# A change to a kernel

A Trainium2 kernel in raw Bass. Each change is traced through the code before it is run; then its result is given, and at the end why.

## The inputs

From the reference program:

~~~python
kernel_name = 'mk_cond_resid_d1_seqx_r4_ac04f9'
~~~

The reference program's inputs, by name, type and shape:

~~~text
x: float32 [32, 64, 1024]
cond_512: float32 [32, 128]
L0_cond_weights: float32 [4, 64, 64, 3]
L0_cond_biases: float32 [4, 64]
L0_cond_mod_w: float32 [4, 64, 128]
L0_cond_mod_b: float32 [4, 64]
~~~

## The kernel

This version passes the check below. Parts that the changes do not touch are left out, as marked.

~~~python
from contextlib import ExitStack
import concourse.bass as bass
from concourse import mybir
F32 = mybir.dt.float32
ACT = mybir.ActivationFunctionType
ALU = mybir.AluOpType
AX_X = mybir.AxisListType.X
P = 128
BLUR = (1, 3, 3, 1)
BLURS = (1, 6, 15, 20, 15, 6, 1)
V_A0, V_B0, V_E1, V_E2, V_D3, V_SB1, V_SB2, NVEC = range(8)
W_S0, W_D3, W_C, W_E2, W_A0, NPV = range(6)
def modulated_conv_kernel(nc, x, cond, weights, biases, mod_w, mod_b, out):
    B, C, L = x.shape
    LAYERS, _, _, K = weights.shape
    STYLE = cond.shape[1]
    PAIRS = B // 2
    SCALE2 = 1.0 / (C * K * K)
    SCALE = float(SCALE2 ** 0.5)
    EPS = 1e-8
    BP = B + 2
    NR, NF, NH = 3, 5, 7
    EDGE = 3
    XW = L + 6
    NO, NE = 259, 260
    NM, NQ = 256, 128
    BASE = 506
    NX, NO_T, NW = 4, 7, 3
    ctx = ExitStack()
    with ctx:
        def sb(name, shape, dt=F32):
            return ctx.enter_context(nc.sbuf_tensor(name, shape, dt))
        def ps(name, shape):
            return ctx.enter_context(nc.psum_tensor(name, shape, F32))
        def sem(name):
            return ctx.enter_context(nc.semaphore(name))
        def bufs(make, name, n, *a):
            return [make(f"{name}{s}", *a) for s in range(n)]
# ... lines 39 to 47 left out
        style = sb("style", [P, LAYERS, B])
# ... lines 49 to 60 left out
        cid1 = sb("cid1", [C, 8, C])
        coef = sb("coef", [C, len(BLUR), 1])
        prod = sb("prod", [C, K, len(BLUR), C])
        F_st = sb("F_st", [P, NF, C])
        V_st = sb("V_st", [P, K, C])
        G_mv = sb("G_mv", [P, K, C])
        w0T = sb("w0T", [P, K, C])
        w2T = sb("w2T", [P, K, C])
# ... lines 69 to 71 left out
        z_st = sb("z_st", [P, 3, P])
        o_st = sb("o_st", [P, 3, C])
        xe = sb("xe", [C, 2, B, 8])
        xse = sb("xse", [C, 2, B, 8])
        x0e = sb("x0e", [P, 2, B, 7])
        ye = sb("ye", [P, 2, B, 6])
        ze = sb("ze", [P, 2, B, 5])
        yc = sb("yc", [P, B])
        zc = sb("zc", [P, B])
        oc = sb("oc", [P, B])
        oe = sb("oe", [C, B, 2, EDGE])
        oep = sb("oep", [P, PAIRS, 2, EDGE])
        xin = bufs(sb, "xin", NX, [P, XW])
        w0s = bufs(sb, "w0s", 2, [P, K, C])
        u = bufs(sb, "u", 2, [P, 2, 3, 260])
        uu = bufs(sb, "uu", 2, [P, 2, 2, NQ + 1])
        A_sb = sb("A_sb", [P, K + 1, C])
        R_sb = bufs(sb, "R_sb", 2, [P, NR, C])
        Hw = bufs(sb, "Hw", NW, [P, 2, NH + 5, C])
        t_sb = bufs(sb, "t_sb", 2, [P, 2, NQ])
        s_sb = bufs(sb, "s_sb", 2, [P, 2, NM])
        z_sb = bufs(sb, "z_sb", 2, [P, L])
        r_sb = sb("r_sb", [P, 2, 2, NM])
        ot = bufs(sb, "ot", NO_T, [P, L])
        p_m2 = ps("p_m2", [P, 2, 512])
        p_m13 = ps("p_m13", [P, 2, 2, 256])
        p_lo = ps("p_lo", [P, 2, 512])
        p_le = ps("p_le", [P, 2, 512])
        p_R, p_H, p_Ho = p_lo, p_le[:, 0], p_le[:, 1]
# ... lines 101 to 104 left out
        w_loaded = sem("w_loaded")
# ... lines 106 to 108 left out
        e_loaded = sem("e_loaded")
# ... lines 110 to 113 left out
        blur_step = sem("blur_step")
        copied = {n: sem(f"copied_{n}") for n in ("styleT", "wsumT", "w0T", "G_mv", "V_st", "F_st", "w2T", "o_st")}
        made = {n: sem(f"made_{n}") for n in ("cid", "bias", "wsum", "style2", "dt", "s0", "e2", "e1", "a0", "vec", "y_st", "z_st",
                                              "zc", "xse", "x0e", "ye", "ze", "yc", "c", "oe", "oep")}
        dve_step = sem("dve_step")
        act_step = sem("act_step")
        sqrt_done = sem("sqrt_done")
# ... lines 121 to 123 left out
        uo_made = sem("uo_made")
        ud_made = sem("ud_made")
        uu_made = sem("uu_made")
        A_made = sem("A_made")
        R_done = sem("R_done")
        R_evac = sem("R_evac")
        H_done = sem("H_done")
        H_evac = sem("H_evac")
        H_added = sem("H_added")
        H_sums1 = sem("H_sums1")
        H_sums = sem("H_sums")
        H_placed = bufs(sem, "H_placed", NW)
        H_crossed = sem("H_crossed")
        m2_done = sem("m2_done")
        m13_done = sem("m13_done")
        t_made = sem("t_made")
        s_made = sem("s_made")
        r_made = sem("r_made")
        z_made = sem("z_made")
        out_made = sem("out_made")
        edge_put = sem("edge_put")
        stored = bufs(sem, "stored", NO_T)
        def wait(eng, s, value):
            if value > 0:
                eng.wait_ge(s, value)
        def placed(p):
            return p // NW + (p % NW > 0)
        def col(v, n):
            return vec[:, v, n:n + 1]
        def pcol(v, p):
            return pvec[:, v, p:p + 1]
        block = ctx.enter_context(nc.Block())
        @block.gpsimd
        def _(pool):
# ... lines 158 to 161 left out
            for t in (z_st, xe, x0e, ye, ze, y_st):
                pool.memset(t[:], 0.0).then_inc(zeroed, 1)
            for j, v in enumerate(BLUR):
                pool.memset(coef[:, j], v / 4).then_inc(coef_made, 1)
            pool.wait_ge(made["s0"], 1)
            pool.wait_ge(e_loaded, 32)
            for side in range(2):
                pool.tensor_tensor(xse[:, side], xe[:, side],
                                   style[0:C, 0, :].unsqueeze(2).to_broadcast([C, B, 8]), ALU.mult)\
                    .then_inc(made["xse"], 1)
            pool.wait_ge(zeroed, 7)
            pool.wait_ge(copied["w2T"], 1)
            for dst, src in ((z_st[C:P, 0, 0:C], w2T[C:P, 0]), (z_st[0:C, 1, 0:C], w2T[0:C, 1]),
                             (z_st[0:C, 1, C:P], w2T[0:C, 0]), (z_st[C:P, 1, 0:C], w2T[C:P, 2]),
                             (z_st[C:P, 1, C:P], w2T[C:P, 1]), (z_st[0:C, 2, C:P], w2T[0:C, 2])):
                pool.tensor_copy(dst, src).then_inc(made["z_st"], 1)
            pool.wait_ge(t_made, 1)
            pool.wait_ge(w_loaded, 16)
            pool.wait_ge(coef_made, len(BLUR))
            n = len(BLUR)
            for k in range(K):
                pool.tensor_tensor(prod[:, k], wn[:, 1, :, k].unsqueeze(1).to_broadcast([C, n, C]),
                                   coef[:].to_broadcast([C, n, C]), ALU.mult).then_inc(blur_step, 1)
            for k in range(K):
                pool.wait_ge(blur_step, K + k)
                pool.tensor_tensor(y_st[0:C, k:k + n], y_st[0:C, k:k + n], prod[:, k], ALU.add).then_inc(blur_step, 1)
            pool.wait_ge(blur_step, 2 * K)
            pool.tensor_copy(y_st[C:P, 4:6], y_st[0:C, 2:4]).then_inc(made["y_st"], 1)
            pool.wait_ge(made["oep"], 2)
            for p in range(PAIRS):
                wait(pool, stored[p % NO_T], 16 * (p // NO_T))
                ends = ot[p % NO_T][:]
                ends = bass.AP(ends.tensor, ends.offset, [list(ends.ap[0]), [L - EDGE, 2], [1, EDGE]])
                pool.tensor_copy(ends, oep[:, p]).then_inc(edge_put, 1)
        @block.sync
        def _(sp):
            sp.dma_start(mwn[:], mod_w.rearrange("(t l) c s -> (l c) t s", t=2)).then_inc(mw_loaded, 16)
            sp.dma_start(wn[:], weights.rearrange("l o i k -> o l i k")).then_inc(w_loaded, 16)
            def load(p):
                wait(sp, le_done, p - NX + 1)
                wait(sp, out_made, p - NX + 1)
                sp.dma_start(xin[p % NX][:, 1:1 + L], x[2 * p:2 * p + 2].rearrange("a c l -> (a c) l"))\
                    .then_inc(x_loaded[p % NX], 16)
            def place_H(p):
                w = Hw[p % NW]
                sp.wait_ge(H_sums, 2 * (p + 1))
                sp.wait_ge(H_evac, p + 1)
                sp.dma_start(w[C:P, 1], w[0:C, 0]).then_inc(H_placed[p % NW], 16)
                sp.dma_start(w[0:C, 1], w[C:P, 0]).then_inc(H_placed[p % NW], 16)
            def store(p):
                if p < PAIRS - 1:
                    sp.wait_ge(out_made, p + 1)
                else:
                    sp.wait_ge(z_made, 2 * PAIRS)
                sp.wait_ge(edge_put, p + 1)
                sp.dma_start(out[2 * p:2 * p + 2].rearrange("a c l -> (a c) l"), ot[p % NO_T][:])\
                    .then_inc(stored[p % NO_T], 16)
            sp.wait_ge(padded, NX)
            for p in range(4):
                load(p)
            sp.wait_ge(zeroed, 3)
            sp.dma_start(xe[:, 0, :, 1:8], x[:, :, 0:7].rearrange("b c n -> c b n")).then_inc(e_loaded, 16)
            sp.dma_start(xe[:, 1, :, 0:7], x[:, :, L - 7:L].rearrange("b c n -> c b n")).then_inc(e_loaded, 16)
            place_H(1)
            for p in range(PAIRS):
                if p + 2 < PAIRS:
                    place_H(p + 2)
                if p + 4 < PAIRS:
                    load(p + 4)
                store(p)
            for s in range(NO_T):
                sp.wait_ge(stored[s], 16 * len(range(s, PAIRS, NO_T)))
        @block.tensor
        def _(pe):
            def taps_transposed(l, bank, c0):
                for k in range(K):
                    for h in range(2):
# ... lines 239 to 289 left out
            def layer0(p, bank, n, first, done):
                for k in range(K):
                    for s in range(2):
                        rows = slice(s * C, (s + 1) * C)
                        for h in range(2):
                            i0 = h * BASE + first + k
                            ins = pe.matmul(bank[h * C:(h + 1) * C, s, 0:n], w0s[p % 2][rows, k, :],
                                            xin[p % NX][rows, i0:i0 + 2 * n - 1:2], start=(k == 0),
                                            stop=(k == K - 1), skip_group_check=True)
                ins.then_inc(done, 1)
            def layer0_odd(p):
                pe.wait_ge(w0s_made, p + 1)
                pe.wait_ge(x_loaded[p % NX], 16 * (p // NX + 1))
                wait(pe, uo_made, p)
                if p > 0:
                    pe.wait_ge(R_evac, 2 * (p + 1))
                layer0(p, p_lo, NO, 1, lo_done)
            def layer0_even(p):
                wait(pe, ud_made, p)
                wait(pe, H_evac, min(p + 1, PAIRS))
                wait(pe, H_sums, 2 * min(p + 1, PAIRS))
                layer0(p, p_le, NE, 0, le_done)
            def compose_R(p):
                pe.wait_ge(A_made, p + 1)
                wait(pe, R_evac, 2 * p)
                pe.wait_ge(uo_made, max(p, 1))
                for b, (even, odd) in enumerate(((((0, 2), 0), ((1,), 0)),
                                                 (((1,), 1), ((0, 2), 0)),
                                                 (((0, 2), 1), ((1, 3), 1)))):
                    for s in range(2):
                        rows = slice(s * C, (s + 1) * C)
                        for h, (blocks, to) in enumerate((even, odd)):
                            ins = pe.matmul(p_R[h * C:(h + 1) * C, s, to * C:(to + len(blocks)) * C], V_st[rows, K - 1 - b, :],
                                            A_sb[rows, blocks[0]:blocks[-1] + 1:2, :], start=(b == 0),
                                            stop=(b == K - 1), skip_group_check=True)
                ins.then_inc(R_done, 1)
            def compose_H(p):
                wait(pe, H_evac, p)
                wait(pe, H_sums, 2 * p)
                pe.wait_ge(R_evac, 2 * (p + 1))
                pe.wait_ge(ud_made, max(p, 1))
                for c in range(NF):
                    for s in range(2):
                        ins = pe.matmul(p_H[s * C:(s + 1) * C, c * C:(c + NR) * C], F_st[0:C, c, :],
                                        R_sb[s][0:C, 0:NR].rearrange("p a c -> p (a c)"), start=(c == 0),
                                        stop=(c == NF - 1), skip_group_check=True)
                        if c < NF - 1:
                            pe.matmul(p_Ho[s * C:(s + 1) * C, (c + 1) * C:(c + NR) * C], F_st[C:P, c, :],
                                      R_sb[s][C:P, 0:NR - 1].rearrange("p a c -> p (a c)"), start=(c == 0),
                                      stop=(c == NF - 2), skip_group_check=True)
                ins.then_inc(H_done, 1)
            def tap(p, h, s, blk):
                return Hw[p % NW][h * C:(h + 1) * C, 0 if h == s else 1, blk, :]
            def product(p, bank, j, blocks):
                for k, blk in enumerate(blocks):
                    for s in range(2):
                        for h in range(2):
                            ins = pe.matmul(bank(h)[s * C:(s + 1) * C], tap(p, h, s, blk),
                                            u[p % 2][h * C:(h + 1) * C, s, j, k:k + NM], start=(k == 0),
                                            stop=(k == len(blocks) - 1), skip_group_check=True)
                return ins
            def product_2(p):
                if p == 0:
                    pe.wait_ge(H_crossed, 2)
                else:
                    pe.wait_ge(H_placed[p % NW], 32 * placed(p))
                pe.wait_ge(uo_made, p + 1)
                wait(pe, s_made, 2 * p)
                def part(c, blocks, moving):
                    for k, blk in enumerate(blocks):
                        for s in range(2):
                            for h in range(2):
                                ins = pe.matmul(p_m2[s * C:(s + 1) * C, h, c * NQ:(c + 1) * NQ], tap(p, h, s, blk),
                                                moving(s, slice(h * C, (h + 1) * C), k), start=(k == 0),
                                                stop=(k == len(blocks) - 1), skip_group_check=True)
                    return ins
                part(0, (10, 11), lambda s, rows, k: u[p % 2][rows, s, 1, 2 * k + 1:2 * k + 2 * NQ:2])
                pe.wait_ge(uu_made, p + 1)
                part(1, (7, 9), lambda s, rows, k: uu[p % 2][rows, s, 0, k:k + NQ])
                part(2, (8, 0), lambda s, rows, k: uu[p % 2][rows, s, 1, k:k + NQ]).then_inc(m2_done, 1)
            def product_1(p):
                pe.wait_ge(ud_made, p + 1)
                wait(pe, z_made, 2 * p)
                product(p, lambda h: p_m13[:, h, 0, 0:NM], 0, (6, 4, 2, 0))
            def product_3(p):
                product(p, lambda h: p_m13[:, h, 1, 0:NM], 2, (5, 3, 1)).then_inc(m13_done, 1)
            layer0_odd(0)
            layer0(0, p_le, NE, 0, le_done)
            pe.wait_ge(copied["V_st"], 1)
            compose_R(0)
            pe.wait_ge(made["cid"], 1)
# ... lines 381 to 425 left out
            def edge_z():
                pe.wait_ge(made["ye"], 1)
                for k in range(3):
                    ins = pe.matmul(p_e[:, 0:2 * B * 4], z_st[:, k, :], ye[:, :, :, k:k + 4],
                                    start=(k == 0), stop=(k == 2))
                ins.then_inc(put["ze"], 1)
            def edge_out():
                pe.wait_ge(made["ze"], 1)
                for k in range(3):
                    for side in range(2):
                        ins = pe.matmul(p_e[side * C:(side + 1) * C, 0:B * EDGE], o_st[:, k, :],
                                        ze[:, side, :, k:k + EDGE], start=(k == 0), stop=(k == 2),
                                        skip_group_check=True)
                ins.then_inc(put["oe"], 1)
            for p in range(PAIRS):
# ... lines 441 to 462 left out
                    edge_out()
                if p + 2 < PAIRS:
                    compose_H(p + 2)
                product_3(p)
                if p == 1:
                    edge_z()
        @block.scalar
        def _(act):
            def copy(o, a, signal=act_step):
                act.activation(o, a, ACT.Copy).then_inc(signal, 1)
            act.dma_start(cn[:], cond).then_inc(cond_loaded, 16)
            act.dma_start(bn[0:LAYERS], mod_b).then_inc(b_loaded, 16)
# ... lines 475 to 483 left out
            V = wn[:, 2].rearrange("o i k -> o k i")
# ... lines 485 to 491 left out
            def make_A(p):
                wait(act, R_done, p)
                act.activation(A_sb[:, 0:K], G_mv[:], ACT.Copy, scale=pcol(W_E2, p)).then_inc(A_made, 1)
            def evac_R(p):
                act.wait_ge(R_done, p + 1)
                wait(act, H_done, p)
                for s in range(2):
                    act.activation(R_sb[s][:], p_R[:, s, 0:NR * C].rearrange("p (a c) -> p a c", c=C),
                                   ACT.Copy, scale=col(V_E1, p * 2 + s)).then_inc(R_evac, 1)
# ... lines 501 to 504 left out
            def evac_H(p):
                act.wait_ge(H_done, p + 1)
                wait(act, m13_done, p - NW + 1)
                wait(act, H_placed[p % NW], 32 * placed(p - NW))
                act.activation(Hw[p % NW][:, 0, 0:NH], p_H[:, 0:NH * C].rearrange("p (a c) -> p a c", c=C), ACT.Copy,
                               scale=pcol(W_A0, p)).then_inc(H_evac, 1)
# ... lines 511 to 524 left out
            act.wait_ge(copied["G_mv"], 1)
            act.wait_ge(padded, NX + 2)
            make_A(0)
            act.wait_ge(made["e1"], 1)
            evac_R(0)
            act.wait_ge(put["FT"], 1)
            act.activation(F_st[:], p_m2[:, 1, 0:NF * C].rearrange("p (a c) -> p a c", c=C), ACT.Copy,
                           scale=1.0 / 32).then_inc(copied["F_st"], 1)
            make_A(1)
            act.wait_ge(put["w2T"], 1)
            copy(w2T[:], p_m13[:, 0, 1, 0:3 * C].rearrange("p (k c) -> p k c", c=C), copied["w2T"])
            scale_w0(1)
            act.wait_ge(made["a0"], 1)
            evac_H(0)
            evac_R(1)
            act.wait_ge(H_sums, 2)
            act.activation(Hw[0][0:C, 1], Hw[0][C:P, 0], ACT.Copy).then_inc(H_crossed, 1)
            make_A(2)
            act.wait_ge(put["oT"], 1)
            act.activation(o_st[:], p_m13[:, 1, 0, 0:3 * C].rearrange("p (a c) -> p a c", c=C), ACT.Copy,
                           scale=0.125).then_inc(copied["o_st"], 1)
            evac_H(1)
            for p in range(PAIRS):
# ... lines 548 to 561 left out
        def _(dve):
# ... lines 563 to 572 left out
            def then():
                dve.wait_ge(*last[0])
            def tt(o, a, b, op, name=None):
                step(dve.tensor_tensor(o, a, b, op), name)
            def ts(o, a, s1, s2=None, op0=ALU.mult, op1=ALU.bypass, name=None):
                if s2 is None:
                    step(dve.tensor_scalar(o, a, s1, None, op0), name)
                else:
                    step(dve.tensor_scalar(o, a, s1, s2, op0, op1), name)
            def stt(o, a, s1, b, op0, op1, name=None):
                step(dve.scalar_tensor_tensor(out=o, in0=a, scalar=s1, in1=b, op0=op0, op1=op1), name)
# ... lines 584 to 621 left out
            def sum_taps(p):
                dve.wait_ge(H_evac, p + 1)
                w = Hw[p % NW]
                dve.scalar_tensor_tensor(out=w[:, 0, 1:6], in0=p_Ho[:, C:6 * C].rearrange("p (a c) -> p a c", c=C),
                                         scalar=pcol(W_A0, p), in1=w[:, 0, 1:6], op0=ALU.mult, op1=ALU.add)\
                   .then_inc(H_added, 1)
                dve.wait_ge(H_added, p + 1)
                dve.tensor_tensor(w[:, 0, 9:6:-1], w[:, 0, 2:7:2], w[:, 0, 1:6:2], ALU.add).then_inc(H_sums1, 1)
                dve.wait_ge(H_sums1, p + 1)
                dve.tensor_tensor(w[:, 0, 10], w[:, 0, 7], w[:, 0, 8], ALU.add).then_inc(H_sums, 1)
                dve.tensor_tensor(w[:, 0, 11], w[:, 0, 9], w[:, 0, 0], ALU.add).then_inc(H_sums, 1)
            def make_uu(p):
                dve.wait_ge(uo_made, p + 1)
                wait(dve, m2_done, p - 1)
                even = u[p % 2][:, :, 1, 0:NO:2]
                even = bass.AP(even.tensor, even.offset, [list(even.ap[0]), list(even.ap[1]), [2, 2], [2, NQ + 1]])
                dve.tensor_tensor(uu[p % 2][:], even,
                                  u[p % 2][:, :, 1, 1:NO:2].unsqueeze(2).to_broadcast([P, 2, 2, NQ + 1]),
                                  ALU.subtract).then_inc(uu_made, 1)
            def add_parts(p):
                dve.wait_ge(t_made, p + 1)
                wait(dve, z_made, 2 * (p - 1))
                for h in range(2):
                    dve.scalar_tensor_tensor(out=s_sb[p % 2][:, h].rearrange("p (j b) -> p b j", b=2),
                                             in0=p_m2[:, h, NQ:3 * NQ].rearrange("p (b j) -> p b j", b=2),
                                             scalar=pcol(W_D3, p),
                                             in1=t_sb[p % 2][:, h].unsqueeze(1).to_broadcast([P, 2, NQ]),
                                             op0=ALU.mult, op1=ALU.add).then_inc(s_made, 1)
            def add_x_first(p):
                dve.wait_ge(s_made, 2 * (p + 1))
                for h in range(2):
                    n1 = EDGE + 1 + h * BASE
                    dve.tensor_tensor(r_sb[:, h], xin[p % NX][:, n1:n1 + 2 * NM].rearrange("p (m a) -> p a m", a=2),
                                      s_sb[p % 2][:, h].unsqueeze(1).to_broadcast([P, 2, NM]), ALU.add)\
                       .then_inc(r_made, 1)
            def finish(p):
                last = p == PAIRS - 1
                to = ot[p % NO_T] if last else z_sb[p % 2]
                dve.wait_ge(m13_done, p + 1)
                dve.wait_ge(s_made, 2 * (p + 1))
                if last:
                    dve.wait_ge(r_made, 2)
                    wait(dve, stored[p % NO_T], 16 * (p // NO_T))
                else:
                    wait(dve, out_made, p - 1)
                for h in range(2):
                    n0, m0 = EDGE + h * BASE, 3 * h
                    add = r_sb[:, h, :, m0:] if last else s_sb[p % 2][:, h, m0:].unsqueeze(1).to_broadcast([P, 2, NM - m0])
                    dve.scalar_tensor_tensor(out=to[:, n0 + 2 * m0:n0 + 2 * NM].rearrange("p (m a) -> p a m", a=2),
                                             in0=p_m13[:, h, :, m0:NM], scalar=pcol(W_D3, p), in1=add,
                                             op0=ALU.mult, op1=ALU.add).then_inc(z_made, 1)
            def add_x(p):
                dve.wait_ge(z_made, 2 * (p + 1))
                wait(dve, stored[p % NO_T], 16 * (p // NO_T))
                dve.tensor_tensor(ot[p % NO_T][:, EDGE:L - EDGE], xin[p % NX][:, EDGE + 1:L - EDGE + 1],
                                  z_sb[p % 2][:, EDGE:L - EDGE], ALU.add).then_inc(out_made, 1)
            dve.wait_ge(put["demod"], 1)
            ts(dt_[:], p_m2[:, 0, 256:256 + LAYERS * B].rearrange("p (l b) -> p l b", b=B), SCALE2, EPS,
               ALU.mult, ALU.add, "dt")
# ... lines 681 to 710 left out
            then()
            dve.wait_ge(put["yc"], 1)
            tt(yc[:], p_m2[:, 0, 0:B], vec[:, V_E1, 0:B], ALU.mult)
            then()
            stt(yc[:], vec[:, V_SB1, 0:B], 2.0, yc[:], ALU.mult, ALU.add, "yc")
            sum_taps(0)
            dve.wait_ge(H_sums, 2)
            dve.tensor_scalar(Hw[0][C:P, 1], Hw[0][0:C, 0], 1.0, None, ALU.mult).then_inc(H_crossed, 1)
            dve.wait_ge(put["zc"], 1)
            tt(zc[:], p_m13[:, 0, 0, 0:B], vec[:, V_E2, 0:B], ALU.mult)
            then()
# ... lines 722 to 729 left out
            def bc(v, rows, width):
                return vec[rows, v, 0:B].unsqueeze(2).to_broadcast([rows.stop - rows.start, B, width])
# ... lines 732 to 744 left out
            def edge_x0():
                dve.wait_ge(put["x0e"], 1)
                edge(x0e[0:C], one_below_the_other, lo, 6, V_A0, V_B0, None)
                then()
                ts(x0e[C:P, :, :, 0:6], x0e[0:C, :, :, 1:7], 1.0, name="x0e")
# ... lines 750 to 755 left out
            def edge_z():
                dve.wait_ge(put["ze"], 1)
                edge(ze, one_after_the_other, all_, 4, V_E2, V_SB2, "ze")
            def edge_out():
                dve.wait_ge(put["oe"], 1)
                for op in range(3):
                    for side in range(2):
                        d = oe[:, :, side, :]
                        if op == 0:
                            tt(d, one_below_the_other(side, EDGE), bc(V_D3, lo, EDGE), ALU.mult)
                        elif op == 1:
                            ts(d, d, bias[0:C, 3:4], op0=ALU.add)
                        else:
                            first = 4 if side else 1
                            tt(d, d, xe[:, side, :, first:first + EDGE], ALU.add, "oe" if side else None)
                    then()
                for s in range(2):
                    ts(oep[s * C:(s + 1) * C], oe[:, s:B:2], 1.0, name="oep")
            for p in range(PAIRS):
                if p + 1 < PAIRS:
                    make_diffs(p + 1)
                add_parts(p)
                if p + 1 < PAIRS:
                    make_uu(p + 1)
                if p == PAIRS - 1:
                    add_x_first(p)
                if p == 0:
                    edge_x0()
                if p == 1:
                    edge_y()
                if p == 2:
                    edge_out()
                if p + 2 < PAIRS:
                    sum_taps(p + 2)
                finish(p)
                if p < PAIRS - 1:
                    add_x(p)
                if p == 1:
                    edge_z()
_INS = ["x", "cond_512", "L0_cond_weights", "L0_cond_biases", "L0_cond_mod_w", "L0_cond_mod_b"]
def kernel(**inputs):
    import numpy as _np
    import concourse.bacc as _bacc
# ... lines 799 to 802 left out
    for name in _INS:
        a = _np.ascontiguousarray(inputs[name])
        arrays[f"in_{name}_dram"] = a
        args.append(nc.dram_tensor(f"in_{name}_dram", a.shape, _mybir.dt.from_np(a.dtype), kind="ExternalInput").ap())
    shape = inputs["x"].shape
    args.append(nc.dram_tensor("out_0_dram", shape, _mybir.dt.float32, kind="ExternalOutput").ap())
# ... lines 809 to 812 left out
~~~

## The check

Each version is built for the chip and then run in the instruction-level simulator with its race detector on. The run must end, and the outputs must be finite and agree with the reference within bounds. A version can fail by a data race, a semaphore race, a deadlock, NaN or inf, wrong values, a read of memory that it has not written, or a refusal by the build. The simulator fills memory that was never written with NaN and refuses most reads of bytes that still belong to an earlier tile.

## Change 1, to the kernel above

~~~diff
--- before.py
+++ after.py
@@ -24,8 +24,10 @@
     XW = L + 6
     NO, NE = 259, 260
     NM, NQ = 256, 128
-    BASE = 506
+    BASE = 508
+    LATE = 4
     NX, NO_T, NW = 4, 7, 3
+    NX_L = EDGE + 384
     ctx = ExitStack()
     with ctx:
         def sb(name, shape, dt=F32):
@@ -61,7 +63,7 @@
         cid1 = sb("cid1", [C, 8, C])
         coef = sb("coef", [C, len(BLUR), 1])
         prod = sb("prod", [C, K, len(BLUR), C])
-        F_st = sb("F_st", [P, NF, C])
+        F_st = sb("F_st", [P, NF + 3, C])
         V_st = sb("V_st", [P, K, C])
         G_mv = sb("G_mv", [P, K, C])
         w0T = sb("w0T", [P, K, C])
@@ -84,14 +86,14 @@
         xin = bufs(sb, "xin", NX, [P, XW])
         w0s = bufs(sb, "w0s", 2, [P, K, C])
         u = bufs(sb, "u", 2, [P, 2, 3, 260])
-        uu = bufs(sb, "uu", 2, [P, 2, 2, NQ + 1])
-        A_sb = sb("A_sb", [P, K + 1, C])
+        uu = bufs(sb, "uu", 2, [P, 2, 2, 2, NQ + 1])
+        A_sb = sb("A_sb", [P, K, C])
         R_sb = bufs(sb, "R_sb", 2, [P, NR, C])
-        Hw = bufs(sb, "Hw", NW, [P, 2, NH + 5, C])
+        Hw = bufs(sb, "Hw", NW, [P, 2, NH + 7, C])
         t_sb = bufs(sb, "t_sb", 2, [P, 2, NQ])
         s_sb = bufs(sb, "s_sb", 2, [P, 2, NM])
         z_sb = bufs(sb, "z_sb", 2, [P, L])
-        r_sb = sb("r_sb", [P, 2, 2, NM])
+        e_sb = sb("e_sb", [P, 2, NM])
         ot = bufs(sb, "ot", NO_T, [P, L])
         p_m2 = ps("p_m2", [P, 2, 512])
         p_m13 = ps("p_m13", [P, 2, 2, 256])
@@ -114,7 +116,7 @@
         blur_step = sem("blur_step")
         copied = {n: sem(f"copied_{n}") for n in ("styleT", "wsumT", "w0T", "G_mv", "V_st", "F_st", "w2T", "o_st")}
         made = {n: sem(f"made_{n}") for n in ("cid", "bias", "wsum", "style2", "dt", "s0", "e2", "e1", "a0", "vec", "y_st", "z_st",
-                                              "zc", "xse", "x0e", "ye", "ze", "yc", "c", "oe", "oep")}
+                                              "zc", "xse", "x0e", "ye", "ze", "yc", "c", "oe", "oep", "F_dup")}
         dve_step = sem("dve_step")
         act_step = sem("act_step")
         sqrt_done = sem("sqrt_done")
@@ -135,19 +137,30 @@
         H_placed = bufs(sem, "H_placed", NW)
         H_crossed = sem("H_crossed")
         m2_done = sem("m2_done")
+        m1_done = sem("m1_done")
+        mid_done = sem("mid_done")
         m13_done = sem("m13_done")
         t_made = sem("t_made")
         s_made = sem("s_made")
-        r_made = sem("r_made")
+        e_made = sem("e_made")
         z_made = sem("z_made")
         out_made = sem("out_made")
         edge_put = sem("edge_put")
+        edges_stored = sem("edges_stored")
         stored = bufs(sem, "stored", NO_T)
         def wait(eng, s, value):
             if value > 0:
                 eng.wait_ge(s, value)
         def placed(p):
             return p // NW + (p % NW > 0)
+        def sum_blocks(eng, p):
+            eng.wait_ge(H_added, p + 1)
+            w = Hw[p % NW]
+            eng.tensor_tensor(w[:, 0, 9:6:-1], w[:, 0, 2:7:2], w[:, 0, 1:6:2], ALU.add).then_inc(H_sums1, 1)
+            eng.tensor_tensor(w[:, 0, 12:14], w[:, 0, 6:1:-4], w[:, 0, 4::-4], ALU.add).then_inc(H_sums, 1)
+            eng.wait_ge(H_sums1, p + 1)
+            eng.tensor_tensor(w[:, 0, 10], w[:, 0, 7], w[:, 0, 8], ALU.add).then_inc(H_sums, 1)
+            eng.tensor_tensor(w[:, 0, 11], w[:, 0, 9], w[:, 0, 0], ALU.add).then_inc(H_sums, 1)
         def col(v, n):
             return vec[:, v, n:n + 1]
         def pcol(v, p):
@@ -163,20 +176,9 @@
                 pool.memset(t[:], 0.0).then_inc(zeroed, 1)
             for j, v in enumerate(BLUR):
                 pool.memset(coef[:, j], v / 4).then_inc(coef_made, 1)
-            pool.wait_ge(made["s0"], 1)
-            pool.wait_ge(e_loaded, 32)
-            for side in range(2):
-                pool.tensor_tensor(xse[:, side], xe[:, side],
-                                   style[0:C, 0, :].unsqueeze(2).to_broadcast([C, B, 8]), ALU.mult)\
-                    .then_inc(made["xse"], 1)
+            pool.wait_ge(made["e2"], 1)
+            pool.wait_ge(w_loaded, 16)
             pool.wait_ge(zeroed, 7)
-            pool.wait_ge(copied["w2T"], 1)
-            for dst, src in ((z_st[C:P, 0, 0:C], w2T[C:P, 0]), (z_st[0:C, 1, 0:C], w2T[0:C, 1]),
-                             (z_st[0:C, 1, C:P], w2T[0:C, 0]), (z_st[C:P, 1, 0:C], w2T[C:P, 2]),
-                             (z_st[C:P, 1, C:P], w2T[C:P, 1]), (z_st[0:C, 2, C:P], w2T[0:C, 2])):
-                pool.tensor_copy(dst, src).then_inc(made["z_st"], 1)
-            pool.wait_ge(t_made, 1)
-            pool.wait_ge(w_loaded, 16)
             pool.wait_ge(coef_made, len(BLUR))
             n = len(BLUR)
             for k in range(K):
@@ -187,12 +189,39 @@
                 pool.tensor_tensor(y_st[0:C, k:k + n], y_st[0:C, k:k + n], prod[:, k], ALU.add).then_inc(blur_step, 1)
             pool.wait_ge(blur_step, 2 * K)
             pool.tensor_copy(y_st[C:P, 4:6], y_st[0:C, 2:4]).then_inc(made["y_st"], 1)
-            pool.wait_ge(made["oep"], 2)
-            for p in range(PAIRS):
+            pool.wait_ge(copied["F_st"], 1)
+            pool.tensor_copy(F_st[C:P, NF:], F_st[0:C, 0:3]).then_inc(made["F_dup"], 1)
+            pool.wait_ge(copied["w2T"], 1)
+            for dst, src in ((z_st[C:P, 0, 0:C], w2T[C:P, 0]), (z_st[0:C, 1, 0:C], w2T[0:C, 1]),
+                             (z_st[0:C, 1, C:P], w2T[0:C, 0]), (z_st[C:P, 1, 0:C], w2T[C:P, 2]),
+                             (z_st[C:P, 1, C:P], w2T[C:P, 1]), (z_st[0:C, 2, C:P], w2T[0:C, 2])):
+                pool.tensor_copy(dst, src).then_inc(made["z_st"], 1)
+            pool.wait_ge(made["s0"], 1)
+            pool.wait_ge(e_loaded, 32)
+            for side in range(2):
+                pool.tensor_tensor(xse[:, side], xe[:, side],
+                                   style[0:C, 0, :].unsqueeze(2).to_broadcast([C, B, 8]), ALU.mult)\
+                    .then_inc(made["xse"], 1)
+            def add_x(p, n0, n1):
+                pool.wait_ge(z_made, 4 * (p + 1))
+                wait(pool, stored[p % NO_T], 16 * (p // NO_T))
+                pool.tensor_tensor(ot[p % NO_T][:, n0:n1], xin[p % NX][:, n0 + 1:n1 + 1],
+                                   z_sb[p % 2][:, n0:n1], ALU.add).then_inc(out_made, 1)
+            def put_edges(p):
+                pool.wait_ge(made["oep"], 2)
                 wait(pool, stored[p % NO_T], 16 * (p // NO_T))
                 ends = ot[p % NO_T][:]
                 ends = bass.AP(ends.tensor, ends.offset, [list(ends.ap[0]), [L - EDGE, 2], [1, EDGE]])
                 pool.tensor_copy(ends, oep[:, p]).then_inc(edge_put, 1)
+            sum_blocks(pool, 1)
+            for p in range(PAIRS):
+                if p > 0:
+                    add_x(p - 1, EDGE, L - EDGE)
+                if p + 2 < PAIRS:
+                    sum_blocks(pool, p + 2)
+                if p >= LATE:
+                    put_edges(p)
+            add_x(PAIRS - 1, EDGE, NX_L)
         @block.sync
         def _(sp):
             sp.dma_start(mwn[:], mod_w.rearrange("(t l) c s -> (l c) t s", t=2)).then_inc(mw_loaded, 16)
@@ -204,18 +233,24 @@
                     .then_inc(x_loaded[p % NX], 16)
             def place_H(p):
                 w = Hw[p % NW]
-                sp.wait_ge(H_sums, 2 * (p + 1))
+                sp.wait_ge(H_sums, 3 * (p + 1))
                 sp.wait_ge(H_evac, p + 1)
                 sp.dma_start(w[C:P, 1], w[0:C, 0]).then_inc(H_placed[p % NW], 16)
                 sp.dma_start(w[0:C, 1], w[C:P, 0]).then_inc(H_placed[p % NW], 16)
             def store(p):
-                if p < PAIRS - 1:
-                    sp.wait_ge(out_made, p + 1)
+                rows = out[2 * p:2 * p + 2].rearrange("a c l -> (a c) l")
+                sp.wait_ge(out_made, p + 1 if p < PAIRS - 1 else PAIRS + 1)
+                if p < LATE:
+                    sp.dma_start(rows[:, EDGE:L - EDGE], ot[p % NO_T][:, EDGE:L - EDGE]).then_inc(stored[p % NO_T], 16)
                 else:
-                    sp.wait_ge(z_made, 2 * PAIRS)
-                sp.wait_ge(edge_put, p + 1)
-                sp.dma_start(out[2 * p:2 * p + 2].rearrange("a c l -> (a c) l"), ot[p % NO_T][:])\
-                    .then_inc(stored[p % NO_T], 16)
+                    sp.wait_ge(edge_put, p - LATE + 1)
+                    sp.dma_start(rows, ot[p % NO_T][:]).then_inc(stored[p % NO_T], 16)
+            def store_edges(p):
+                sp.wait_ge(made["oep"], 2)
+                ends = out[2 * p:2 * p + 2].rearrange("a c l -> (a c) l")
+                for side in range(2):
+                    sp.dma_start(ends[:, side * (L - EDGE):side * (L - EDGE) + EDGE], oep[:, p, side])\
+                        .then_inc(edges_stored, 16)
             sp.wait_ge(padded, NX)
             for p in range(4):
                 load(p)
@@ -229,6 +264,9 @@
                 if p + 4 < PAIRS:
                     load(p + 4)
                 store(p)
+                if LATE <= p < 2 * LATE:
+                    store_edges(p - LATE)
+            sp.wait_ge(edges_stored, 32 * LATE)
             for s in range(NO_T):
                 sp.wait_ge(stored[s], 16 * len(range(s, PAIRS, NO_T)))
         @block.tensor
@@ -303,40 +341,46 @@
                 wait(pe, uo_made, p)
                 if p > 0:
                     pe.wait_ge(R_evac, 2 * (p + 1))
+                wait(pe, e_made, 2 * (p - 1))
                 layer0(p, p_lo, NO, 1, lo_done)
             def layer0_even(p):
                 wait(pe, ud_made, p)
                 wait(pe, H_evac, min(p + 1, PAIRS))
-                wait(pe, H_sums, 2 * min(p + 1, PAIRS))
+                wait(pe, H_added, min(p + 1, PAIRS))
                 layer0(p, p_le, NE, 0, le_done)
             def compose_R(p):
                 pe.wait_ge(A_made, p + 1)
                 wait(pe, R_evac, 2 * p)
                 pe.wait_ge(uo_made, max(p, 1))
-                for b, (even, odd) in enumerate(((((0, 2), 0), ((1,), 0)),
-                                                 (((1,), 1), ((0, 2), 0)),
-                                                 (((0, 2), 1), ((1, 3), 1)))):
+                for b, (even, odd) in enumerate((((slice(0, 3, 2), 0, 2), (slice(1, 2), 0, 1)),
+                                                 ((slice(1, 2), 1, 1), (slice(0, 3, 2), 0, 2)),
+                                                 ((slice(0, 3, 2), 1, 2), (slice(1, 3), 1, 2)))):
                     for s in range(2):
                         rows = slice(s * C, (s + 1) * C)
-                        for h, (blocks, to) in enumerate((even, odd)):
-                            ins = pe.matmul(p_R[h * C:(h + 1) * C, s, to * C:(to + len(blocks)) * C], V_st[rows, K - 1 - b, :],
-                                            A_sb[rows, blocks[0]:blocks[-1] + 1:2, :], start=(b == 0),
+                        for h, (blocks, to, n) in enumerate((even, odd)):
+                            ins = pe.matmul(p_R[h * C:(h + 1) * C, s, to * C:(to + n) * C], V_st[rows, K - 1 - b, :],
+                                            A_sb[rows, blocks, :], start=(b == 0),
                                             stop=(b == K - 1), skip_group_check=True)
                 ins.then_inc(R_done, 1)
             def compose_H(p):
                 wait(pe, H_evac, p)
-                wait(pe, H_sums, 2 * p)
+                wait(pe, H_added, p)
                 pe.wait_ge(R_evac, 2 * (p + 1))
                 pe.wait_ge(ud_made, max(p, 1))
+                def part(bank, row, s, f, a, n, to, **k):
+                    rows = slice(row * C, (row + 1) * C)
+                    return pe.matmul(bank[s * C:(s + 1) * C, to * C:(to + n) * C], F_st[rows, f, :],
+                                     R_sb[s][rows, a:a + n].rearrange("p a c -> p (a c)"), skip_group_check=True, **k)
                 for c in range(NF):
                     for s in range(2):
-                        ins = pe.matmul(p_H[s * C:(s + 1) * C, c * C:(c + NR) * C], F_st[0:C, c, :],
-                                        R_sb[s][0:C, 0:NR].rearrange("p a c -> p (a c)"), start=(c == 0),
-                                        stop=(c == NF - 1), skip_group_check=True)
+                        part(p_H, 0, s, c, 0, 2 if c < 3 else 3, c, start=(c == 0), stop=(c == NF - 1))
                         if c < NF - 1:
-                            pe.matmul(p_Ho[s * C:(s + 1) * C, (c + 1) * C:(c + NR) * C], F_st[C:P, c, :],
-                                      R_sb[s][C:P, 0:NR - 1].rearrange("p a c -> p (a c)"), start=(c == 0),
-                                      stop=(c == NF - 2), skip_group_check=True)
+                            part(p_Ho, 1, s, c, 0, 2, c + 1, start=(c == 0), stop=False)
+                if p == 0:
+                    pe.wait_ge(made["F_dup"], 1)
+                for c in range(3):
+                    for s in range(2):
+                        ins = part(p_Ho, 1, s, NF + c, 2, 1, c + 2, start=False, stop=(c == 2))
                 ins.then_inc(H_done, 1)
             def tap(p, h, s, blk):
                 return Hw[p % NW][h * C:(h + 1) * C, 0 if h == s else 1, blk, :]
@@ -348,6 +392,14 @@
                                             u[p % 2][h * C:(h + 1) * C, s, j, k:k + NM], start=(k == 0),
                                             stop=(k == len(blocks) - 1), skip_group_check=True)
                 return ins
+            def part(p, bank, blocks, moving):
+                for k, blk in enumerate(blocks):
+                    for s in range(2):
+                        for h in range(2):
+                            ins = pe.matmul(bank(h)[s * C:(s + 1) * C], tap(p, h, s, blk),
+                                            moving(slice(h * C, (h + 1) * C), s, k), start=(k == 0),
+                                            stop=(k == len(blocks) - 1), skip_group_check=True)
+                return ins
             def product_2(p):
                 if p == 0:
                     pe.wait_ge(H_crossed, 2)
@@ -355,24 +407,29 @@
                     pe.wait_ge(H_placed[p % NW], 32 * placed(p))
                 pe.wait_ge(uo_made, p + 1)
                 wait(pe, s_made, 2 * p)
-                def part(c, blocks, moving):
-                    for k, blk in enumerate(blocks):
-                        for s in range(2):
-                            for h in range(2):
-                                ins = pe.matmul(p_m2[s * C:(s + 1) * C, h, c * NQ:(c + 1) * NQ], tap(p, h, s, blk),
-                                                moving(s, slice(h * C, (h + 1) * C), k), start=(k == 0),
-                                                stop=(k == len(blocks) - 1), skip_group_check=True)
-                    return ins
-                part(0, (10, 11), lambda s, rows, k: u[p % 2][rows, s, 1, 2 * k + 1:2 * k + 2 * NQ:2])
-                pe.wait_ge(uu_made, p + 1)
-                part(1, (7, 9), lambda s, rows, k: uu[p % 2][rows, s, 0, k:k + NQ])
-                part(2, (8, 0), lambda s, rows, k: uu[p % 2][rows, s, 1, k:k + NQ]).then_inc(m2_done, 1)
+                w, ww = u[p % 2], uu[p % 2]
+                part(p, lambda h: p_m2[:, h, 0:NQ], (10, 11),
+                     lambda rows, s, k: w[rows, s, 1, 2 * k + 1:2 * k + 2 * NQ:2])
+                pe.wait_ge(uu_made, 2 * (p + 1))
+                part(p, lambda h: p_m2[:, h, NQ:2 * NQ], (7, 9), lambda rows, s, k: ww[rows, s, 1, 0, k:k + NQ])
+                part(p, lambda h: p_m2[:, h, 2 * NQ:3 * NQ], (8, 0), lambda rows, s, k: ww[rows, s, 1, 1, k:k + NQ])\
+                    .then_inc(m2_done, 1)
             def product_1(p):
+                wait(pe, z_made, 4 * p)
+                ww = uu[p % 2]
+                part(p, lambda h: p_m13[:, h, 0, 0:NQ], (6, 2), lambda rows, s, k: ww[rows, s, 0, 0, k:k + NQ])
+                part(p, lambda h: p_m13[:, h, 0, NQ:2 * NQ], (4, 0), lambda rows, s, k: ww[rows, s, 0, 1, k:k + NQ])\
+                    .then_inc(m1_done, 1)
+            def product_1_mid(p):
                 pe.wait_ge(ud_made, p + 1)
-                wait(pe, z_made, 2 * p)
-                product(p, lambda h: p_m13[:, h, 0, 0:NM], 0, (6, 4, 2, 0))
+                pe.wait_ge(uo_made, min(p + 2, PAIRS))
+                pe.wait_ge(R_evac, 2 * min(p + 3, PAIRS))
+                w = u[p % 2]
+                part(p, lambda h: p_lo[:, h, 2 * NQ:3 * NQ], (12, 13),
+                     lambda rows, s, k: w[rows, s, 0, 2 * k + 1:2 * k + 2 * NQ:2]).then_inc(mid_done, 1)
             def product_3(p):
-                product(p, lambda h: p_m13[:, h, 1, 0:NM], 2, (5, 3, 1)).then_inc(m13_done, 1)
+                bank = (lambda h: p_m13[:, h, 1, 0:NM]) if p < PAIRS - 1 else (lambda h: p_le[:, h, 0:NM])
+                product(p, bank, 2, (5, 3, 1)).then_inc(m13_done, 1)
             layer0_odd(0)
             layer0(0, p_le, NE, 0, le_done)
             pe.wait_ge(copied["V_st"], 1)
@@ -463,6 +520,7 @@
                     edge_out()
                 if p + 2 < PAIRS:
                     compose_H(p + 2)
+                product_1_mid(p)
                 product_3(p)
                 if p == 1:
                     edge_z()
@@ -528,7 +586,7 @@
             act.wait_ge(made["e1"], 1)
             evac_R(0)
             act.wait_ge(put["FT"], 1)
-            act.activation(F_st[:], p_m2[:, 1, 0:NF * C].rearrange("p (a c) -> p a c", c=C), ACT.Copy,
+            act.activation(F_st[:, 0:NF], p_m2[:, 1, 0:NF * C].rearrange("p (a c) -> p a c", c=C), ACT.Copy,
                            scale=1.0 / 32).then_inc(copied["F_st"], 1)
             make_A(1)
             act.wait_ge(put["w2T"], 1)
@@ -537,7 +595,7 @@
             act.wait_ge(made["a0"], 1)
             evac_H(0)
             evac_R(1)
-            act.wait_ge(H_sums, 2)
+            act.wait_ge(H_sums, 3)
             act.activation(Hw[0][0:C, 1], Hw[0][C:P, 0], ACT.Copy).then_inc(H_crossed, 1)
             make_A(2)
             act.wait_ge(put["oT"], 1)
@@ -625,56 +683,61 @@
                 dve.scalar_tensor_tensor(out=w[:, 0, 1:6], in0=p_Ho[:, C:6 * C].rearrange("p (a c) -> p a c", c=C),
                                          scalar=pcol(W_A0, p), in1=w[:, 0, 1:6], op0=ALU.mult, op1=ALU.add)\
                    .then_inc(H_added, 1)
-                dve.wait_ge(H_added, p + 1)
-                dve.tensor_tensor(w[:, 0, 9:6:-1], w[:, 0, 2:7:2], w[:, 0, 1:6:2], ALU.add).then_inc(H_sums1, 1)
-                dve.wait_ge(H_sums1, p + 1)
-                dve.tensor_tensor(w[:, 0, 10], w[:, 0, 7], w[:, 0, 8], ALU.add).then_inc(H_sums, 1)
-                dve.tensor_tensor(w[:, 0, 11], w[:, 0, 9], w[:, 0, 0], ALU.add).then_inc(H_sums, 1)
             def make_uu(p):
                 dve.wait_ge(uo_made, p + 1)
-                wait(dve, m2_done, p - 1)
-                even = u[p % 2][:, :, 1, 0:NO:2]
-                even = bass.AP(even.tensor, even.offset, [list(even.ap[0]), list(even.ap[1]), [2, 2], [2, NQ + 1]])
-                dve.tensor_tensor(uu[p % 2][:], even,
-                                  u[p % 2][:, :, 1, 1:NO:2].unsqueeze(2).to_broadcast([P, 2, 2, NQ + 1]),
-                                  ALU.subtract).then_inc(uu_made, 1)
+                dve.wait_ge(ud_made, p + 1)
+                wait(dve, m13_done, p - 1)
+                for s in range(2):
+                    even = u[p % 2][:, s, 0:2, 0:NO:2]
+                    even = bass.AP(even.tensor, even.offset, [list(even.ap[0]), list(even.ap[1]), [2, 2], [2, NQ + 1]])
+                    dve.tensor_tensor(uu[p % 2][:, s], even,
+                                      u[p % 2][:, s, 0:2, 1:NO:2].unsqueeze(2).to_broadcast([P, 2, 2, NQ + 1]),
+                                      ALU.subtract).then_inc(uu_made, 1)
             def add_parts(p):
                 dve.wait_ge(t_made, p + 1)
-                wait(dve, z_made, 2 * (p - 1))
+                wait(dve, z_made, 4 * (p - 1))
                 for h in range(2):
-                    dve.scalar_tensor_tensor(out=s_sb[p % 2][:, h].rearrange("p (j b) -> p b j", b=2),
+                    dve.scalar_tensor_tensor(out=s_sb[p % 2][:, h].rearrange("p (b j) -> p b j", b=2),
                                              in0=p_m2[:, h, NQ:3 * NQ].rearrange("p (b j) -> p b j", b=2),
                                              scalar=pcol(W_D3, p),
                                              in1=t_sb[p % 2][:, h].unsqueeze(1).to_broadcast([P, 2, NQ]),
                                              op0=ALU.mult, op1=ALU.add).then_inc(s_made, 1)
-            def add_x_first(p):
+            def add_mid(p):
+                dve.wait_ge(mid_done, p + 1)
                 dve.wait_ge(s_made, 2 * (p + 1))
+                wait(dve, z_made, 4 * p)
                 for h in range(2):
-                    n1 = EDGE + 1 + h * BASE
-                    dve.tensor_tensor(r_sb[:, h], xin[p % NX][:, n1:n1 + 2 * NM].rearrange("p (m a) -> p a m", a=2),
-                                      s_sb[p % 2][:, h].unsqueeze(1).to_broadcast([P, 2, NM]), ALU.add)\
-                       .then_inc(r_made, 1)
+                    dve.scalar_tensor_tensor(out=e_sb[:, h].rearrange("p (b j) -> p b j", b=2),
+                                             in0=p_lo[:, h, 2 * NQ:3 * NQ].unsqueeze(1).to_broadcast([P, 2, NQ]),
+                                             scalar=pcol(W_D3, p),
+                                             in1=s_sb[p % 2][:, h].rearrange("p (b j) -> p b j", b=2),
+                                             op0=ALU.mult, op1=ALU.add).then_inc(e_made, 1)
             def finish(p):
+                def parity(a, from_, add):
+                    for h in range(2):
+                        n0, n = EDGE + h * BASE, BASE // 4 if h == 0 else NQ
+                        to = z_sb[p % 2][:, n0:n0 + 4 * n].rearrange("p (j b a) -> p b j a", b=2, a=2)
+                        dve.scalar_tensor_tensor(out=to[:, :, :, a], in0=from_(h)[:, :, 0:n], scalar=pcol(W_D3, p),
+                                                 in1=add[:, h].rearrange("p (b j) -> p b j", b=2)[:, :, 0:n],
+                                                 op0=ALU.mult, op1=ALU.add).then_inc(z_made, 1)
                 last = p == PAIRS - 1
-                to = ot[p % NO_T] if last else z_sb[p % 2]
-                dve.wait_ge(m13_done, p + 1)
-                dve.wait_ge(s_made, 2 * (p + 1))
                 if last:
-                    dve.wait_ge(r_made, 2)
-                    wait(dve, stored[p % NO_T], 16 * (p // NO_T))
+                    dve.wait_ge(m1_done, p + 1)
                 else:
-                    wait(dve, out_made, p - 1)
-                for h in range(2):
-                    n0, m0 = EDGE + h * BASE, 3 * h
-                    add = r_sb[:, h, :, m0:] if last else s_sb[p % 2][:, h, m0:].unsqueeze(1).to_broadcast([P, 2, NM - m0])
-                    dve.scalar_tensor_tensor(out=to[:, n0 + 2 * m0:n0 + 2 * NM].rearrange("p (m a) -> p a m", a=2),
-                                             in0=p_m13[:, h, :, m0:NM], scalar=pcol(W_D3, p), in1=add,
-                                             op0=ALU.mult, op1=ALU.add).then_inc(z_made, 1)
-            def add_x(p):
-                dve.wait_ge(z_made, 2 * (p + 1))
+                    dve.wait_ge(m13_done, p + 1)
+                dve.wait_ge(e_made, 2 * (p + 1))
+                wait(dve, out_made, p - 1)
+                parity(0, lambda h: p_m13[:, h, 0].rearrange("p (b j) -> p b j", b=2), e_sb)
+                if last:
+                    dve.wait_ge(m13_done, p + 1)
+                odd = p_le[:, :, 0:NM] if last else p_m13[:, :, 1]
+                parity(1, lambda h: odd[:, h].rearrange("p (j b) -> p b j", b=2), s_sb[p % 2])
+            def add_x_last():
+                p = PAIRS - 1
+                dve.wait_ge(z_made, 4 * PAIRS)
                 wait(dve, stored[p % NO_T], 16 * (p // NO_T))
-                dve.tensor_tensor(ot[p % NO_T][:, EDGE:L - EDGE], xin[p % NX][:, EDGE + 1:L - EDGE + 1],
-                                  z_sb[p % 2][:, EDGE:L - EDGE], ALU.add).then_inc(out_made, 1)
+                dve.tensor_tensor(ot[p % NO_T][:, NX_L:L - EDGE], xin[p % NX][:, NX_L + 1:L - EDGE + 1],
+                                  z_sb[p % 2][:, NX_L:L - EDGE], ALU.add).then_inc(out_made, 1)
             dve.wait_ge(put["demod"], 1)
             ts(dt_[:], p_m2[:, 0, 256:256 + LAYERS * B].rearrange("p (l b) -> p l b", b=B), SCALE2, EPS,
                ALU.mult, ALU.add, "dt")
@@ -714,7 +777,8 @@
             then()
             stt(yc[:], vec[:, V_SB1, 0:B], 2.0, yc[:], ALU.mult, ALU.add, "yc")
             sum_taps(0)
-            dve.wait_ge(H_sums, 2)
+            sum_blocks(dve, 0)
+            dve.wait_ge(H_sums, 3)
             dve.tensor_scalar(Hw[0][C:P, 1], Hw[0][0:C, 0], 1.0, None, ALU.mult).then_inc(H_crossed, 1)
             dve.wait_ge(put["zc"], 1)
             tt(zc[:], p_m13[:, 0, 0, 0:B], vec[:, V_E2, 0:B], ALU.mult)
@@ -777,19 +841,16 @@
                 add_parts(p)
                 if p + 1 < PAIRS:
                     make_uu(p + 1)
-                if p == PAIRS - 1:
-                    add_x_first(p)
                 if p == 0:
                     edge_x0()
                 if p == 1:
                     edge_y()
                 if p == 2:
                     edge_out()
+                add_mid(p)
                 if p + 2 < PAIRS:
                     sum_taps(p + 2)
                 finish(p)
-                if p < PAIRS - 1:
-                    add_x(p)
                 if p == 1:
                     edge_z()
 _INS = ["x", "cond_512", "L0_cond_weights", "L0_cond_biases", "L0_cond_mod_w", "L0_cond_mod_b"]
~~~

### Trace

1. The hunks, in order.
- Constants: `BASE` 506 to 508, new `LATE = 4`, `NX_L = EDGE + 384` = 387.
- Buffers: `F_st` has 8 blocks, `uu` gains a dimension, `A_sb` loses block 3, `Hw` has 14 blocks, `e_sb` replaces `r_sb`.
- Semaphores: `F_dup`, `m1_done`, `mid_done`, `e_made` and `edges_stored` are added, `r_made` is removed.
- `sum_blocks` takes the block sums out of `sum_taps`. It runs on DVE for pair 0 and on Pool for the rest, with three `H_sums` increments.
- Pool: setup is reordered, `F_dup` is added, and Pool takes over `add_x`. `put_edges` is for p >= 4 only.
- SP: partial stores for p < 4, `store_edges`, and new counts on `H_sums` and `out_made`.
- PE: `compose_R`, `compose_H`, `product_1`, the new `product_1_mid` in `p_lo` columns 256:384, and the last `product_3` in `p_le`.
- ACT: `F_st[:, 0:NF]` and `H_sums` 3.
- DVE: `make_uu`, `add_parts`, `add_mid`, `finish` and `add_x_last`.

2. Sizes. The old upper half ended at 3 + 506 + 512 = 1021 = L - EDGE, so L = 1024 and `XW` = 1030. The even layer-0 read now reaches 508 + 2 + 2*259 = 1028, inside the row. The pad memset is on left-out lines. In `finish`, h = 0 writes 3..510 with n = 127, and h = 1 writes 511..1022 with n = 128, inside `z_sb`. The stores stop at 1021 in the middle section. `store_edges` on p = 4..7 and the final wait of `32 * LATE` imply at least 8 pairs. PAIRS = 8 is used below.

3. Is the extra fast-filter step right? The even filter is T = (6,4,2,0). `sum_blocks` makes 12 = 6+4 and 13 = 2+0 through `6:1:-4` and `4::-4`. `uu[..,0,0]` holds u[2m]-u[2m+1] and takes (6,2). `uu[..,0,1]` holds u[2m+2]-u[2m+1] and takes (4,0). The shared part takes (12,13) on u[2j+1] and u[2j+3]. Each sum expands to the four taps of its output. The largest `uu` source index is 2 + 256 = 258, and 259 entries exist.

4. Is `compose_H` still complete? Even blocks c < 3 now use R blocks 0 and 1, so F[c]·R[2] is missing at column c+2. The odd half of R column 2 is now V·A2 from `slice(1, 3)`, equal to the even half's. `part(p_Ho, 1, s, NF + c, 2, 1, c + 2, ...)` with the copied F blocks adds it to `p_Ho` columns 2..4. The odd columns 1..5 are folded into `w[:, 0, 1:6]`. The Trainium skill says a matmul without `first_mm` adds where the written bit is set. Only c = 0 starts the bank. Algebra closed.

5. `A_sb` block 3 had an initialiser on a left-out line; whether that line still indexes block K cannot be settled, and no verdict rests on it.

6. Does the middle product clash in `p_lo`? `layer0_odd` writes columns 0..258, which overlap 256:384. `product_1_mid(0)` waits `uo_made` 2 and `R_evac` 6, so odd(1) and R(2) are out. `layer0_odd(p)` waits `e_made` 2*(p-1): odd(2) waits for 2, which is `add_mid(0)`. At p = 7 the mins hold both waits at 8 and 16. `compose_R(p)` follows `uo_made` p. Each bank user is fenced, provided odd(p+1) is the one issued in trip p. The waits of `compose_H(p+2)` (`ud_made` p+2, R(p+2) evacuated) agree with that order.

7. Does last-pair `product_3` clobber `p_le`? `product_1_mid(7)` on the same queue waits `ud_made` 8, and H(7) was drained before even(7). The last `parity(0, ...)` reads the `p_m13` banks after `m1_done` 8 while PE writes `p_lo` and `p_le`. These are different banks.

8. `uu` reuse: `make_uu(p)` waits `m13_done` p-1, which follows the reads by `product_1(p-2)` and `product_2(p-2)`. Counts: `uu_made` is 2 per pair against `2 * (p + 1)`, `z_made` 4 per pair against `4 * p`, and `e_made` 2 per pair. All agree.

9. `H_sums` has increments from two engines. Can Pool's for pair 1 meet ACT's wait for 3? Pool starts with `wait_ge(H_added, 2)`. DVE waits for `H_sums` 3 itself after `sum_blocks(dve, 0)`, before the printed later `sum_taps`. The placement of `sum_taps(1)` is left out. After that Pool alone increments, in order, and SP waits for 3(p+1). No fault follows from printed lines.

10. Pool-side progress: `add_x(p-1)` at trip p needs `z_made` 4p. `sum_blocks(p+2)` follows it. Of DVE's work of trip p, H(p+2) itself needs only what is done before `finish(p)`, so no cycle through `finish(p)`. `put_edges(4)` needs `oep`, made in DVE trip 2. `finish(p)` waits `out_made` p-1, the second-previous add, which Pool has been free to do.

11. `out_made` now has two writers. Pool increments it for pairs 0..6 in full, then `add_x(PAIRS - 1, EDGE, NX_L)`. DVE increments it once in `add_x_last`. SP waits `out_made, p + 1 if p < PAIRS - 1 else PAIRS + 1`. The last value, 9, needs all increments and is sound. Is the value 7 for `store(6)` sound?

12. `store(6)` wants Pool's seventh increment, from `add_x(6, ...)`, issued in Pool trip 7 after `z_made` 28. Must that be complete before DVE's increment? `add_x_last` waits `z_made` 32 and `stored[0]` 16. `stored[0]` at 16 is only the store of pair 0. `finish(7)` waits `out_made` 6, `e_made` 16, `m1_done` 8 and `m13_done` 8. `out_made` 6 covers pairs 0..5 only.

13. Could another engine carry the order? Pool's last `sum_blocks` is pair 7, issued in Pool trip 5, before `add_x(6)`. After `add_x(6)` Pool signals only `edge_put`, which SP alone reads in the printed lines, and `out_made`. PE's `product_1(7)` waits `z_made` 28, a DVE signal. The printed waits give no path from completion of `add_x(6)` to `add_x_last`.

14. The count is then: Pool's six increments plus DVE's one make 7. SP passes `wait_ge(out_made, 7)` and stores `ot[6]` with Pool's `add_x(6)` possibly still writing it. `edge_put` 3 does not close this: `put_edges(6)` runs in trip 6, before `add_x(6)` in trip 7. The Trainium skill says engines run independent streams and synchronise only through semaphores. Timing makes the bad schedule unlikely, but no edge forbids it.

15. Forecast. The filter algebra, the PSUM fences and the counts close. The fault left is the shared `out_made`: the wait of 7 can be met by Pool's add for pair 6 or by DVE's tail add for pair 7. A race detector would be expected to report this as a semaphore race before values are compared. The possible data race on `ot[6]` is its consequence. The left-out pad and `A_sb` lines stay as smaller risks.

Verdict before the run: it fails with a semaphore race (chance of passing: 26 in 100).

### Result

The version deadlocked.

~~~text
DeadlockException: Deadlock detected!
simulate(): machine quiescent with 5 timeline(s) still parked — deadlock:
  Core 0: SP is stuck at I-421 (EventSemaphore, just before kernel.py:247): out_made (Sem191) is 16 and must be >= 17. Everything found on this core that adds to it has run; PL I-258 (TensorTensor, kernel.py:208) is the last in program order.
  Core 0: PE is stuck at I-3716 (EventSemaphore, just after kernel.py:391): barrier_Pool_Activation_PE_DVE_SP_release (Sem97) is 0 and must be >= 1. PL I-3723 (EventSemaphore) would add 4, but comes 1 instruction after I-3722, where PL is stuck.
  Core 0: PL is stuck at I-3722 (EventSemaphore, just after kernel.py:208): barrier_Pool_Activation_PE_DVE_SP_gather (Sem96) is 3 and must be >= 4. SP I-3719 (Drain) would add 1, but comes 7 instructions after I-421, where SP is stuck.
  Core 0: DVE is stuck at I-3718 (EventSemaphore, just after kernel.py:720): barrier_Pool_Activation_PE_DVE_SP_release (Sem97) is 0 and must be >= 1. PL I-3723 (EventSemaphore) would add 4, but comes 1 instruction after I-3722, where PL is stuck.
  Core 0: ACT is stuck at I-3714 (EventSemaphore, just after kernel.py:572): barrier_Pool_Activation_PE_DVE_SP_release (Sem97) is 0 and must be >= 1. PL I-3723 (EventSemaphore) would add 4, but comes 1 instruction after I-3722, where PL is stuck.
~~~

## Trying a fix

SP is parked before the store of the last pair: out_made is 16 and must be 17, so PAIRS is 16. Pool supplies all 16: fifteen from add_x(p - 1, EDGE, L - EDGE) and one from add_x(PAIRS - 1, EDGE, NX_L). The seventeenth belongs to add_x_last, which the change defines but no printed line calls; the DVE loop only lost its old add_x call. The PE, PL, DVE and ACT lines are the closing barrier waiting for SP. The repair must run add_x_last after the loop, because columns NX_L to L - EDGE also need their sum. With that call the race of steps 11 to 14 becomes real, with 15 in place of 7: the DVE increment could fill in for Pool's add_x(14). So add_x_last must first wait for out_made 15.

~~~diff
--- before.py
+++ after.py
@@ -736,4 +736,5 @@
                 p = PAIRS - 1
                 dve.wait_ge(z_made, 4 * PAIRS)
+                dve.wait_ge(out_made, PAIRS - 1)
                 wait(dve, stored[p % NO_T], 16 * (p // NO_T))
                 dve.tensor_tensor(ot[p % NO_T][:, NX_L:L - EDGE], xin[p % NX][:, NX_L + 1:L - EDGE + 1],
@@ -854,4 +855,5 @@
                 if p == 1:
                     edge_z()
+            add_x_last()
 _INS = ["x", "cond_512", "L0_cond_weights", "L0_cond_biases", "L0_cond_mod_w", "L0_cond_mod_b"]
 def kernel(**inputs):
~~~

The call brings out_made to 17 and fills the tail of the last pair. The new wait counts only Pool's fifteen full adds, and Pool reaches them without any signal from add_x_last, so it adds no cycle. Pool's last add is ordered after the counted ones, and DVE's increment after the wait. The two last adds write disjoint columns. What remains is a value error or a race on left-out lines that the deadlock hid. Chance of passing: 85 in 100.

The patched version passed the check.

The pass shows that the deadlock is gone; the version was not run on a chip. The call and the wait were not tested apart. The patch cures the fault. It gives up an overlap: DVE's tail add now waits for Pool's add of pair 14, which a semaphore of its own for the tail would avoid. One correction: "the DVE loop only lost its old add_x call" is false, as it also lost `add_x_first` and gained `add_mid(p)`.

## Why change 1 failed

The deciding rule comes from the code and the message: the issued calls must supply at least as many increments as a wait needs, and a definition supplies none. Before the change, `store` waited for `z_made` at the last pair, and the DVE loop issued the `finish` call that raised it. A chip would hang too; the Trainium skill's page on debugging hangs lists unsatisfiable semaphore waits as a cause.

The trace in hindsight. Step 11 failed: "DVE increments it once in `add_x_last`" took the definition for a call, and so called the last wait sound when it could not be met. Step 15's claim that the counts close is false for the same reason. The last hunk removes `add_x(p)` from the DVE loop, and the loop's end is printed, followed directly by `_INS`. A search for callers would have shown a certain deadlock.

Steps 12 to 15 therefore describe a race that the failing version cannot have: all its increments of `out_made` come from Pool. Such a race would arise if the call alone were added (not run). In the patched version `add_x_last` first waits for `out_made` at `PAIRS - 1`. Those increments can only be Pool's, so DVE's own comes after every one that `store(14)` counts.

Step 2 took 8 pairs from a lower bound, but PAIRS is 16. The last pair in steps 6, 7 and 11 is thus 15, and the last `out_made` wait is 17, not 9. In step 12 the last slot is `stored[1]` at 32, and `finish` waits for `out_made` 14. In step 13 the last `sum_blocks` is for pair 15, in trip 13. In step 14 the disputed value would be 15. Step 7 is also wrong that PE may write `p_lo` during the last `parity(0, ...)`: `finish` first waits for `e_made`, which follows `mid_done`, so only the writes to `p_le` can overlap that read. Its conclusion about the banks stands. Step 10 tested Pool for a cycle, but no step counted the last SP wait against calls actually made.

To carry over. When a change moves work into a new helper and raises a wait to include its signal, find the helper's call, then add up the increments that calls really issue against the final wait.
